# Second layer norm's moments moved to accumulator outputs for the first twelve tiles, with retimed window gathers and early TensorE filler matmuls

A Trainium2 kernel in raw Bass, reviewed for correctness before it was run.

## The reference

~~~python
import numpy as np
import jax
import jax.numpy as jnp
def _softmax(x, axis=-1):
    return jax.nn.softmax(x, axis=axis)
def _gelu(x):
    return jax.nn.gelu(x, approximate=True)
def _silu(x):
    return jax.nn.silu(x)
def _sigmoid(x):
    return jax.nn.sigmoid(x)
def _layernorm(x, axis=-1, eps=1e-05):
    m = jnp.mean(x, axis=axis, keepdims=True)
    v = jnp.var(x, axis=axis, keepdims=True)
    return (x - m) / jnp.sqrt(v + eps)
def _scatter_add(tgt, idx, src, axis=0):
    return tgt.at[idx].add(src)
def _segment_sum(src, seg, n):
    return jax.ops.segment_sum(src, seg, n)
kernel_name = 'mk_flamingo_gated_d1_seqx_r4_b667d5'
def setup_inputs(seed: int=0):
    np.random.seed(seed)
    _w = jnp.asarray
    def _rec_inputs():
        import jax
        import jax.numpy as jnp
        _rk = jax.random.key(seed)
        x = -0.0003929 + 0.9999 * jax.random.normal(jax.random.fold_in(_rk, 1), (4, 512, 256), jnp.float32)
        _lenS = 512 - jax.random.randint(jax.random.fold_in(_rk, 7), (4,), 0, max(1, 512 // 4) + 1, jnp.int32)
        _lenS2 = 1601 - jax.random.randint(jax.random.fold_in(_rk, 8), (4,), 0, max(1, 1601 // 4) + 1, jnp.int32)
        _ctx_1024P = jax.random.normal(jax.random.fold_in(_rk, 11), (4, 16, 256), jnp.float32)
        _ctx_1024c = jax.random.dirichlet(jax.random.fold_in(_rk, 511), 0.3 * jnp.ones((16,), jnp.float32), (4, 1601))
        _ctx_1024t = jnp.einsum('bsk,bkd->bsd', _ctx_1024c, _ctx_1024P)
        _ctx_1024t = _ctx_1024t * jax.lax.rsqrt(jnp.mean(jnp.square(_ctx_1024t)) + 1e-12) * 0.953939
        ctx_1024 = -0.000514642 + 1.00011 * (_ctx_1024t + 0.3 * jax.random.normal(jax.random.fold_in(_rk, 611), (4, 1601, 256), jnp.float32))
        itok_BxS_0_511 = jax.random.randint(jax.random.fold_in(_rk, 12), (4, 512), 0, 128, jnp.int32)
        _g = jax.random.normal(jax.random.fold_in(_rk, 9001), (2, 1), jnp.float32)
        _g = jnp.sign(_g) * jnp.maximum(jnp.abs(_g), 1.0) + (_g == 0) * 1.0
        g_xattn = _g[0]
        g_ffn = _g[1]
        return (x, ctx_1024, itok_BxS_0_511, g_xattn, g_ffn)
    x, ctx_1024, itok_BxS_0_511, g_xattn, g_ffn = _rec_inputs()
    def _L0_xattn_setup():
        import jax, jax.numpy as jnp
        import numpy as np
        Q_DIM = 256
        KV_DIM = 256
        D_ATTN = 256
        N_HEADS = 16
        HDIM = D_ATTN // N_HEADS
        LOOKBACK = 3
        KW = LOOKBACK + 1
        SCALE = HDIM ** (-0.5)
        B, LQ, LKV = (4, 1024, 128)
        def _split_heads(x):
            b, l, _ = x.shape
            return x.reshape(b, l, N_HEADS, HDIM).transpose(0, 2, 1, 3)
        key = jax.random.key(seed)
        ks = jax.random.split(key, 6)
        q = jax.random.normal(ks[0], (B, LQ, Q_DIM), dtype=jnp.float32)
        kv_src = jax.random.normal(ks[1], (B, LKV, KV_DIM), dtype=jnp.float32)
        seg_id = jnp.sort(jax.random.randint(ks[2], (B, LQ), 0, LKV), axis=-1)
        Wq = jax.random.normal(ks[3], (D_ATTN, Q_DIM), dtype=jnp.float32) * Q_DIM ** (-0.5)
        Wkv = jax.random.normal(ks[4], (2 * D_ATTN, KV_DIM), dtype=jnp.float32) * KV_DIM ** (-0.5)
        Wo = jax.random.normal(ks[5], (Q_DIM, D_ATTN), dtype=jnp.float32) * D_ATTN ** (-0.5)
        return {'q': q, 'kv_src': kv_src, 'seg_id': seg_id, 'Wq': Wq, 'Wkv': Wkv, 'Wo': Wo}
    _L0_xattn_all = _L0_xattn_setup()
    _L0_xattn_in = {k: v for k, v in _L0_xattn_all.items() if k in ('Wq', 'Wkv', 'Wo')}
    del _L0_xattn_all
    def _L0_ffn_setup():
        import jax, jax.numpy as jnp
        import numpy as np
        TOP_K = 2
        key = jax.random.key(seed)
        ks = jax.random.split(key, 6)
        B, S, H, F, E = (4, 512, 256, 1024, 8)
        scale = 0.02
        x = jax.random.normal(ks[0], (B, S, H), dtype=jnp.float32)
        gate_w = jax.random.normal(ks[1], (E, H), dtype=jnp.float32) * scale
        w1 = jax.random.normal(ks[2], (E, H, F), dtype=jnp.float32) * scale
        b1 = jnp.zeros((E, F), dtype=jnp.float32)
        w2 = jax.random.normal(ks[3], (E, F, H), dtype=jnp.float32) * scale
        b2 = jnp.zeros((E, H), dtype=jnp.float32)
        return {'x': x, 'gate_w': gate_w, 'w1': w1, 'b1': b1, 'w2': w2, 'b2': b2}
    _L0_ffn_all = _L0_ffn_setup()
    _L0_ffn_in = {k: v for k, v in _L0_ffn_all.items() if k in ('gate_w', 'w1', 'b1', 'w2', 'b2')}
    del _L0_ffn_all
    return {'x': x, 'ctx_1024': ctx_1024, 'itok_BxS_0_511': itok_BxS_0_511, 'g_xattn': g_xattn, 'g_ffn': g_ffn, 'L0_xattn_Wq': _L0_xattn_in['Wq'], 'L0_xattn_Wkv': _L0_xattn_in['Wkv'], 'L0_xattn_Wo': _L0_xattn_in['Wo'], 'L0_ffn_gate_w': _L0_ffn_in['gate_w'], 'L0_ffn_w1': _L0_ffn_in['w1'], 'L0_ffn_b1': _L0_ffn_in['b1'], 'L0_ffn_w2': _L0_ffn_in['w2'], 'L0_ffn_b2': _L0_ffn_in['b2']}
def reference(x, ctx_1024, itok_BxS_0_511, g_xattn, g_ffn, L0_xattn_Wq, L0_xattn_Wkv, L0_xattn_Wo, L0_ffn_gate_w, L0_ffn_w1, L0_ffn_b1, L0_ffn_w2, L0_ffn_b2):
    import jax
    import jax.numpy as jnp
    def _L0_xattn_ref(q, kv_src, seg_id, Wq, Wkv, Wo):
        import jax, jax.numpy as jnp
        import numpy as np
        Q_DIM = 256
        KV_DIM = 256
        D_ATTN = 256
        N_HEADS = 16
        HDIM = D_ATTN // N_HEADS
        LOOKBACK = 3
        KW = LOOKBACK + 1
        SCALE = HDIM ** (-0.5)
        B, LQ, LKV = (4, 1024, 128)
        def _split_heads(x):
            b, l, _ = x.shape
            return x.reshape(b, l, N_HEADS, HDIM).transpose(0, 2, 1, 3)
        b, lq, _ = q.shape
        lkv = kv_src.shape[1]
        qh = _split_heads(q @ Wq.T)
        kv = kv_src @ Wkv.T
        k, v = jnp.split(kv, 2, axis=-1)
        kh = _split_heads(k)
        vh = _split_heads(v)
        offsets = jnp.arange(KW)
        gather = seg_id[:, :, None] - offsets
        neg_mask = gather < 0
        gc = jnp.clip(gather, 0, lkv - 1)
        b_idx = jnp.arange(b)[:, None, None]
        k_sel = kh[b_idx, :, gc].transpose(0, 3, 1, 2, 4)
        v_sel = vh[b_idx, :, gc].transpose(0, 3, 1, 2, 4)
        scores = jnp.einsum('bhqd,bhqkd->bhqk', qh, k_sel) * SCALE
        neg_inf = jnp.finfo(scores.dtype).min
        scores = jnp.where(neg_mask[:, None, :, :], neg_inf, scores)
        probs = jax.nn.softmax(scores, axis=-1)
        out = jnp.einsum('bhqk,bhqkd->bhqd', probs, v_sel)
        out = out.transpose(0, 2, 1, 3).reshape(b, lq, D_ATTN)
        return out @ Wo.T
    def _L0_ffn_ref(x, gate_w, w1, b1, w2, b2):
        import jax, jax.numpy as jnp
        import numpy as np
        TOP_K = 2
        E = gate_w.shape[0]
        gate_logits = jnp.einsum('bsh,eh->bse', x, gate_w)
        gate_probs = jax.nn.softmax(gate_logits, axis=-1)
        top_v, top_i = jax.lax.top_k(gate_probs, TOP_K)
        onehot = jax.nn.one_hot(top_i, E, dtype=x.dtype)
        comb_w = jnp.einsum('bsk,bske->bse', top_v, onehot)
        out = jnp.zeros_like(x)
        for e in range(E):
            h = jax.nn.silu(jnp.einsum('bsh,hf->bsf', x, w1[e]) + b1[e])
            y = jnp.einsum('bsf,fh->bsh', h, w2[e]) + b2[e]
            out = out + y * comb_w[..., e:e + 1]
        return out
    x = x + jnp.tanh(g_xattn[0]) * _L0_xattn_ref(_layernorm(x, axis=-1), ctx_1024, itok_BxS_0_511, L0_xattn_Wq, L0_xattn_Wkv, L0_xattn_Wo)
    x = x + jnp.tanh(g_ffn[0]) * _L0_ffn_ref(_layernorm(x, axis=-1), L0_ffn_gate_w, L0_ffn_w1, L0_ffn_b1, L0_ffn_w2, L0_ffn_b2)
    return x
_drawn_inputs = setup_inputs
def setup_inputs(seed=0):
    import zlib
    import numpy as np
    out = dict(_drawn_inputs(seed))
    spreads = {'L0_ffn_b1': (0.0, 0.8), 'L0_ffn_b2': (0.0, 0.381)}
    factors = {}
    for name, (base, spread) in spreads.items():
        noise = np.random.default_rng([zlib.crc32(name.encode()), seed]).standard_normal(out[name].shape)
        drawn = base * np.exp(spread * noise) if base else spread * noise
        out[name] = jnp.asarray(drawn.astype(out[name].dtype))
    for name, factor in factors.items():
        out[name] = (out[name] * factor).astype(out[name].dtype)
    return out
~~~

## The kernel before

This version passed the check below.

Parts that the change does not touch are left out, as marked.

~~~python
from contextlib import ExitStack, nullcontext
import concourse.bass as bass
from concourse import mybir
P = 128
F32 = mybir.dt.float32
F16 = mybir.dt.float16
BF16 = mybir.dt.bfloat16
I32 = mybir.dt.int32
U8 = mybir.dt.uint8
U32 = mybir.dt.uint32
ALU = mybir.AluOpType
ACT = mybir.ActivationFunctionType
AX_X = mybir.AxisListType.X
HEADS, WIN, TOP_K = 16, 4, 2
EPS = 1e-5
MASKED = -3.0e38
X_SCALE, W_SCALE, H_SCALE = 64.0, 64.0, 4.0
W_UNSCALE = 1.0 / (H_SCALE * W_SCALE) / W_SCALE
def flamingo_layer(nc, x, ctx_in, seg, g_xattn, g_ffn, Wq, Wkv, Wo, gate_w, w1, b1, w2, b2, out):
    B, S, D = x.shape
    CTX = ctx_in.shape[1]
    E, _, F = w1.shape
    T = B * S // P
    TPB = S // P
    HD = D // HEADS
    KC = D // P
    FC = F // P
    NT = T * TOP_K + E - 1
    FULL = T * TOP_K
    N_TOK = B * S
    CHUNKS = CTX // P
    CTX_ROWS = CTX + WIN - 1
    SLOTS, HOME = 8, 4
    LATE = T - 4
    UNITS = 4 * E
    UC = KC * F // 2
    assert TPB == 4 and KC == 2 and FC == 8 and T == 16 and UNITS == 2 * T and D == 256
    XD = D + E
    b2_split = nc.dram_tensor("b2_split", (2, E, D), F16).ap()
    xd = nc.dram_tensor("tokens_split", (N_TOK, XD), F32).ap()
    kv_near = [nc.dram_tensor(f"near_rows_{b}", (P, 2 * D), F32).ap() for b in range(B)]
    kv_all = nc.dram_tensor("all_rows", (B * CTX_ROWS, 2 * D), F32).ap()
# ... lines 43 to 51 left out
    with ExitStack() as ctx:
        def sb(name, shape, dt):
            return ctx.enter_context(nc.sbuf_tensor(name, shape, dt))
        def sem(name):
            return ctx.enter_context(nc.semaphore(name))
# ... lines 57 to 59 left out
        WT = sb("WT", [P, 2, KC, D], F32)
# ... lines 61 to 202 left out
        ps = ctx.enter_context(nc.psum_tensor("ps", [P, 8, 512], F32))
# ... lines 204 to 217 left out
        ps_from = ps[:, 7, 256:512]
        ps_prev = ps[:, 7, 128:256]
        ps_list = ps[:, 7, :]
        ps_tile = ps[:, 3, :]
        kv_bank = [ps[:, i, :] for i in (4, 5, 6, 7)]
        ps_x16 = ps[:, 0, :].bitcast(F16)
        ps_h = [ps[:, 1:3, :].rearrange("p a c -> p (a c)"), ps[:, 3:5, :].rearrange("p a c -> p (a c)")]
        ps_y = [ps[:, 5, :], ps[:, 6, :]]
        names = """unused x_in0 x_in1 x_in2 x_in3 seg_in wkv_in ctx_in0 ctx_in1 wraw_in small_in w_in0 w_in1 consts cast_consts
            seg_f seg_top_ok seg_top_ps segt_ps segt_ok seg_max_ok seg_flag win_ok
            wkvT_ps wkvT_ok0 wkvT_ok1 ctxT_ps ctxT_ok0 ctxT_ok1 kv_ps kv_ok0 kv_ok1 kv_out0 kv_out1 kv_out2 kv_out3
            wT_ps wT_ok small_ps small_T gates_t b2_in b2_hi_ok b2_lo_ok b2_rows_in b2_split_out
            g_ctx g_ctxT_ps g_ctxT g_kv_ps g_kv g_stored
            stats1 aggr1 var1 rstd1_ok shift1_ok xn_ok xnT_ps xnT_ok q_ps sel_in0 sel_in1 sel_in2 sel_in3 sel_in4 sel_in5 sel_in6 sel_in7
            kprod scored masked topped shifted exped summed inverted prob_ok v_ok v_ok_dve aT_ps aT_ok o_ps
            x1_ok stats2 aggr2 var2_ok rstd2_ok shift2_ok x2_ok x2hi_ok xsplit_ok xd_out0 xd_out1 xd_out2 x2T_ps x2T_ok logit_ps logit_ok
            w_hi_ok w_lo_ok out_in
            rt rt_exp rt_ps b2_zeroed row_ps row_ok pad_hot_ok pad_ps pad_ok span_ps span_ok from_ps from_ok prev_ok tables list_ps tile_ps tile_ok prev_ps comb_in
            slot_w_ok gathered0 gathered1 gathered2 gathered3 xT_ps xT_ok h_ps silu_ok hhi_ok hlo_ok y_half y_ps y_low_ok y_ok scattered out_done""".split()
        s = {n: sem(n) for n in names}
        block = ctx.enter_context(nc.Block())
        def wait(eng, name, value):
            if not isinstance(value, int) or value > 0:
                eng.wait_ge(s[name], value)
        def slot(u):
            c = u % SLOTS
            if c < HOME:
                return sel[:, c, :, :]
            spot = 16 + 2 * (c - HOME)
            return w_parts[:, spot:spot + 2, :, :].rearrange("p u a c -> p (u a c)").bitcast(F32)\
                .rearrange("p (j c) -> p j c", j=WIN)
# ... lines 249 to 255 left out
        def logits_at(u):
            return ps_logit[:, 0:E] if u < LATE else ps_late[1][:, 0:E]
        def norm_call(u):
            return u // 2 if u < LATE else u - LATE // 2
        def tile_count(eng):
# ... lines 261 to 289 left out
        def _(sp):
# ... lines 291 to 295 left out
            def tokens_in(b):
                sp.dma_start(xs[:, TPB * b:TPB * b + TPB, :], x_v[:, TPB * b:TPB * b + TPB, :]).then_inc(s[f"x_in{b}"], 16)
            tokens_in(1)
            def chunk(n, done, src, dst):
                sp.dma_start(ctx_g, ctx_rows[bass.ds(src, P), :]).then_inc(s["g_ctx"], 16)
                sp.wait_ge(s["g_kv"], n + 1)
                sp.dma_start(kv_all[bass.ds(dst, P), :], kv_g).then_inc(s["g_stored"], 16)
                wait(sp, "g_stored", done * 16 + 16)
                sp.sem_inc(s["unused"], 1)
            general = flag(sp)
            with sp.If(general > 0):
                with sp.Fori(0, B) as b:
# ... lines 308 to 311 left out
                    for i in range(WIN - 1):
                        sp.dma_start(kv_all[bass.ds(b * CTX_ROWS + (CTX + i), 1), :], kv_g[P - 1:P, :])\
                            .then_inc(s["g_stored"], 16)
                    wait(sp, "g_stored", b * (16 * (CHUNKS + WIN)) + 16 * (CHUNKS + WIN))
                    sp.sem_inc(s["unused"], 1)
            for b in range(B):
# ... lines 318 to 325 left out
            def step(t):
# ... lines 327 to 338 left out
                if added:
                    sp.wait_ge(s["x1_ok"], t - 1)
                    sp.dma_start(out_v[t - 2], xs[:, t - 2, :]).then_inc(s["out_in"], 16)
                if t == 13:
                    for b in range(B):
# ... lines 344 to 361 left out
            tiles = tile_count(sp)
            wait(sp, "scattered", tiles * 16)
            sp.sem_inc(s["unused"], 1)
        @block.gpsimd
        def _(pool):
            pool.memset(ident[:, :], 0.0).then_inc(s["consts"], 1)
            pool.memset(not_ahead[:, :], 0.0).then_inc(s["consts"], 1)
            pool.memset(ones16[:, :], 1.0).then_inc(s["consts"], 1)
            pool.memset(half[:, :], -0.5).then_inc(s["consts"], 1)
            pool.memset(sixteen[:, :], 16.0).then_inc(s["consts"], 1)
# ... lines 372 to 384 left out
            pool.affine_select(out=far_ahead[:, :], in_=far_ahead[:, :], compare_op=ALU.not_equal, fill=4096.0, base=0,
                               pattern=[[-1, P]], channel_multiplier=1).then_inc(s["consts"], 1)
            def first_norms(n, some):
                pool.wait_ge(s["aggr1"], some.stop)
                pool.tensor_scalar(rstd1[:, some], mv1[:, some, 1], EPS, None, ALU.add).then_inc(s["var1"], 1)
                pool.wait_ge(s["var1"], 2 * n - 1)
                pool.tensor_tensor(rstd1[:, some], rstd1[:, some], half[:, some], ALU.pow).then_inc(s["rstd1_ok"], 1)
                pool.wait_ge(s["rstd1_ok"], n)
                pool.tensor_tensor(shift1[:, some], mv1[:, some, 0], rstd1[:, some], ALU.mult).then_inc(s["var1"], 1)
                pool.wait_ge(s["var1"], 2 * n)
                pool.tensor_scalar(shift1[:, some], shift1[:, some], -1.0, None, ALU.mult).then_inc(s["shift1_ok"], 1)
            first_norms(1, slice(0, TPB))
            pool.wait_ge(s["win_ok"], 1)
            general = flag(pool)
            with pool.If(general > 0):
                pool.wait_ge(s["g_stored"], 16 * B * (CHUNKS + WIN))
            def values(u):
                pool.wait_ge(s["prob_ok"], u + 1)
                v = slot(u)[:, :, D:2 * D].rearrange("p j (h d) -> p j h d", d=HD)
                pr = prob[:, u % 2, :, :].rearrange("p j (h o) -> p j h o", o=1).to_broadcast([P, WIN, HEADS, HD])
                pool.tensor_tensor(v, v, pr, ALU.mult).then_inc(s["v_ok"], 1)
            def norms(u, n):
                some, i = slice(u % 4, u % 4 + n), norm_call(u)
                pool.wait_ge(s["aggr2"], u + n)
                wait(pool, "x2_ok", u + n - 4)
                pool.tensor_scalar(var2[:, 0:n], mv2[:, some, 1], EPS, X_SCALE ** -2, ALU.add, ALU.mult)\
                    .then_inc(s["var2_ok"], 1)
                pool.wait_ge(s["var2_ok"], i + 1)
                pool.tensor_tensor(rstd2[:, some], var2[:, 0:n], half[:, 0:n], ALU.pow).then_inc(s["rstd2_ok"], 1)
                pool.wait_ge(s["rstd2_ok"], i + 1)
                for c in range(some.start, some.stop):
                    last = pool.tensor_scalar(shift2[:, c:c + 1], mv2[:, c:c + 1, 0], rstd2[:, c:c + 1], -1.0, ALU.mult,
                                              ALU.mult)
                last.then_inc(s["shift2_ok"], 1)
            def gather(u):
                if u % TPB == 0:
                    pool.wait_ge(s[f"kv_out{u // TPB}"], 16)
                wait(pool, "aT_ps", u - SLOTS + 1)
                window = slot(u).rearrange("p j c -> p (j c)")
                with pool.If(general < 1):
                    pool.indirect_dma_start(window, None, kv_near[u // TPB],
                                            bass.IndirectOffsetOnAxis(win_near[:, u:u + 1], 0))\
                        .then_inc(s[f"sel_in{u % SLOTS}"], 16)
                with pool.Else():
                    pool.indirect_dma_start(window, None, kv_all,
                                            bass.IndirectOffsetOnAxis(win_all[:, u:u + 1], 0))\
                        .then_inc(s[f"sel_in{u % SLOTS}"], 16)
            def remainder(u):
                n, m = u % 2, u % 3
                pool.wait_ge(s["x2hi_ok"], u + 1)
                pool.tensor_tensor(xsplit[:, m, D:2 * D], x2[:, n, :], xsplit[:, m, 0:D], ALU.subtract)\
                    .then_inc(s["xsplit_ok"], 1)
            for u in range(HOME):
                gather(u)
            first_norms(2, slice(TPB, T))
            pool.wait_ge(s["b2_hi_ok"], 1)
            pool.tensor_scalar(b2_raw[:, :], b2_raw[:, :], 16.0, None, ALU.mult).then_inc(s["b2_lo_ok"], 1)
            pool.wait_ge(s["b2_lo_ok"], 1)
            pool.tensor_tensor(b2_lo[:, :], b2_raw[:, :], b2_hi[:, :], ALU.subtract).then_inc(s["b2_lo_ok"], 1)
            for t in range(T - 1):
                if t >= 1:
                    values(t - 1)
                if t >= 4 and t % 2 == 0:
                    norms(t - 4, 2)
                if t + 4 < T:
                    gather(t + 4)
                if 4 <= t < T - 2:
                    remainder(t - 4)
            values(T - 2)
            remainder(T - 6)
            norms(T - 4, 1)
            remainder(T - 5)
            norms(T - 3, 1)
            remainder(T - 4)
            norms(T - 2, 1)
            remainder(T - 3)
            norms(T - 1, 1)
            remainder(T - 2)
            remainder(T - 1)
            pool.wait_ge(s["o_ps"], T)
            pool.memset(b2_wide, 0.0).then_inc(s["b2_zeroed"], 1)
# ... lines 466 to 470 left out
            def moe(q, k, live):
# ... lines 472 to 480 left out
                if live(4):
                    with filled(pool, tiles[0] if tiles else None, q + 4):
                        wait(pool, "slot_w_ok", q + 1)
                        pool.indirect_dma_start(xg[k], None, xd, bass.IndirectOffsetOnAxis(slot_row[:, at(q + 4)], 0))\
                            .then_inc(s[f"gathered{k}"], 16)
                if live(-1):
                    if q == 1:
                        pool.wait_ge(s["out_in"], 16 * T)
                    with filled(pool, tiles[0] if tiles else None, q - 1):
                        wait(pool, "scattered", q * 16 - 16)
                        pool.wait_ge(s["y_ok"], q)
                        pool.indirect_dma_start(out_rows, bass.IndirectOffsetOnAxis(slot_row[:, at(q - 1)], 0),
                                                y_sb[(k + 3) % 4], None, compute_op=ALU.add).then_inc(s["scattered"], 16)
            expert_steps(moe, 4, 1)
            wait(pool, "scattered", tiles[0] * 16)
            pool.sem_inc(s["unused"], 1)
        @block.scalar
        def _(act):
            act.dma_start(ctx0[:, 0, :], ctx_first[:, 0, :]).then_inc(s["ctx_in0"], 16)
            act.dma_start(xs[:, 0:TPB, :], x_v[:, 0:TPB, :]).then_inc(s["x_in0"], 16)
            act.dma_start(gates[:, 0:1], g_xattn.rearrange("(o n) -> o n", o=1).to_broadcast([P, 1]))\
                .then_inc(s["small_in"], 16)
# ... lines 503 to 511 left out
            act.activation(WkvT[:, 0, :], ps[:, 2, :], ACT.Copy).then_inc(s["wkvT_ok0"], 1)
            general = flag(act)
            def chunk(n):
                act.wait_ge(s["g_ctxT_ps"], n + 1)
                act.activation(ctxT_g.rearrange("p k c -> p (k c)"), ps[:, 6, 0:256], ACT.Copy).then_inc(s["g_ctxT"], 1)
                act.wait_ge(s["g_kv_ps"], n + 1)
                act.activation(kv_g, ps[:, 5, :], ACT.Copy).then_inc(s["g_kv"], 1)
            with act.If(general > 0):
                with act.Fori(0, B * (CHUNKS + 1)) as n:
                    chunk(n)
            act.wait_ge(s["kv_ps"], 1)
            act.activation(kv_sb[:, 0, :], kv_bank[0], ACT.Copy).then_inc(s["kv_ok0"], 1)
            def first_x(u):
                act.wait_ge(s["shift1_ok"], 1 if u < TPB else 2)
                wait(act, "xnT_ps", u - 1)
                act.activation(xn[:, u % 2, :], xs[:, u, :], ACT.Identity, scale=rstd1[:, u:u + 1],
                               bias=shift1[:, u:u + 1]).then_inc(s["xn_ok"], 1)
            def first_turned(u):
                act.wait_ge(s["xnT_ps"], u + 1)
                wait(act, "q_ps", u)
                act.activation(xnT[:, :, :].rearrange("p k c -> p (k c)"), ps_t[:, 0:256], ACT.Copy)\
                    .then_inc(s["xnT_ok"], 1)
            def exponentials(t):
                act.wait_ge(s["shifted"], t + 1)
                act.activation(weight[t % 2].rearrange("p j h -> p (j h)"),
                               score[t % 2].rearrange("p j h -> p (j h)"), ACT.Exp,
                               scale=float(HD) ** -0.5).then_inc(s["exped"], 1)
            def attended(u):
                act.wait_ge(s["aT_ps"], u + 1)
                wait(act, "o_ps", u)
                act.activation(aT[:, :, :].rearrange("p k c -> p (k c)"), ps_a[:, 0:256], ACT.Copy)\
                    .then_inc(s["aT_ok"], 1)
            def second_x(u):
                n, c = u % 2, u % 4
                act.wait_ge(s["shift2_ok"], norm_call(u) + 1)
                wait(act, "x2T_ps", u - 1)
                wait(act, "xsplit_ok", u - 1)
                act.activation(x2[:, n, :], xs[:, u, :], ACT.Identity, scale=rstd2[:, c:c + 1],
                               bias=shift2[:, c:c + 1]).then_inc(s["x2_ok"], 1)
            def first_half(u):
                act.wait_ge(s["x2_ok"], u + 1)
                wait(act, f"xd_out{u % 3}", 16 * (u // 3))
                act.activation(xsplit[:, u % 3, 0:D], x2[:, u % 2, :], ACT.Copy).then_inc(s["x2hi_ok"], 1)
            def token_out(u):
                act.wait_ge(s["xsplit_ok"], u + 1)
                act.dma_start(xd_v[u][:, 0:D], xsplit[:, u % 3, :].bitcast(F32)).then_inc(s[f"xd_out{u % 3}"], 16)
            def second_turned(u):
                act.wait_ge(s["x2T_ps"], u + 1)
                wait(act, "logit_ps", u)
                act.activation(x2T[:, :, :].rearrange("p k c -> p (k c)"), turned_at(u), ACT.Copy).then_inc(s["x2T_ok"], 1)
            def logits_kept(u):
                act.wait_ge(s["logit_ps"], u + 1)
                act.activation(logit[:, u, :], logits_at(u), ACT.Copy, scale=1.0 / X_SCALE).then_inc(s["logit_ok"], 1)
            first_x(0)
            act.wait_ge(s["wT_ps"], 1)
# ... lines 567 to 573 left out
            first_x(2)
            first_turned(1)
            act.wait_ge(s["kv_ps"], 4)
            act.activation(kv_sb[:, 3, :], kv_bank[3], ACT.Copy).then_inc(s["kv_ok0"], 1)
            act.wait_ge(s["small_ps"], 1)
            act.activation(gateT[:, :, :].rearrange("p k c -> p (k c)"), ps[:, 3, 0:KC * E], ACT.Copy)\
                .then_inc(s["small_T"], 1)
            act.activation(b1T[:, :], ps[:, 3, 64:64 + E * FC], ACT.Copy).then_inc(s["small_T"], 1)
            act.wait_ge(s["small_in"], 64)
            act.activation(tanh_g[:, :], gates[:, :], ACT.Tanh).then_inc(s["gates_t"], 1)
            act.wait_ge(s["b2_in"], 16)
            act.activation(b2_hi[:, :], b2_raw[:, :], ACT.Copy, scale=16.0).then_inc(s["b2_hi_ok"], 1)
            for t in range(T - 1):
                if t >= 5:
                    token_out(t - 5)
                if t + 3 < T:
                    first_x(t + 3)
                exponentials(t)
                if t >= 4:
                    second_x(t - 4)
                    first_half(t - 4)
                if t >= 1:
                    attended(t - 1)
                if t + 2 < T:
                    first_turned(t + 2)
                if t >= 5:
                    logits_kept(t - 5)
                if t >= 4:
                    second_turned(t - 4)
            logits_kept(T - 6)
            exponentials(T - 1)
# ... lines 605 to 618 left out
            act.wait_ge(s["rt"], RT_SHIFT)
            act.activation(r_ex[:, 0:LATE, :], r_tmp[:, 0:LATE, :], ACT.Exp).then_inc(s["rt_exp"], 1)
            logits_kept(T - 4)
            second_x(T - 2)
# ... lines 623 to 632 left out
            act.wait_ge(s["rt"], RT_SHIFT_LATE)
            act.activation(r_ex[:, LATE:T, :], r_tmp[:, LATE:T, :], ACT.Exp).then_inc(s["rt_exp"], 1)
            for u in (T - 2, T - 1):
                token_out(u)
            act.activation(var2[:, 0:1], half[:, 0:1], ACT.Silu).then_inc(s["unused"], 1)
            act.wait_ge(s["rt"], RT_COMB)
            act.dma_start(xd.rearrange("(t p) d -> p t d", p=P)[:, :, D:XD], r_comb[:, :, :]).then_inc(s["comb_in"], 16)
# ... lines 640 to 655 left out
            def split_weights(u):
                raw, to = unit_places(act, places, u)
                wait(act, "w_lo_ok", u - 1)
                act.activation(part(to, 0), place(raw), ACT.Copy, scale=W_SCALE).then_inc(s["w_hi_ok"], 1)
            act.wait_ge(s["rt"], RT_ORDER)
            for k in range(2):
# ... lines 662 to 664 left out
            def moe(q, k, live):
                if live(0):
                    n = k % 2
                    with filled(act, tiles, q):
                        e = act.value_load(tile_e[0:1, at(q)], min_val=0, max_val=E - 1)
                        biases = b1T[:, bass.ds(e * FC, FC)]
                        for c in range(FC):
                            if c % 4 == 0:
                                act.wait_ge(s["h_ps"], q * 2 + (c // 4 + 1))
                                wait(act, "hlo_ok", q * 2 - 4 + (c // 4 + 1))
                            act.activation(h32[n][:, c * P:c * P + P], ps_h[n][:, c * P:c * P + P], ACT.Silu,
                                           bias=biases[:, c:c + 1], scale=1.0 / (X_SCALE * W_SCALE))\
# ... lines 677 to 679 left out
                if q == 0:
                    act.wait_ge(s["from_ps"], 1)
                    act.activation(e_from[:, :], ps_from[0:E, 0:1], ACT.Copy).then_inc(s["from_ok"], 1)
                    act.wait_ge(s["from_ok"], 1)
                    act.activation(e_prev[:, :], ones16[0:E, :], ACT.Copy, scale=e_from[:, 0:1]).then_inc(s["prev_ok"], 1)
            act.wait_ge(s["rt"], RT_LIST)
            tiles = tile_count(act)
            expert_steps(moe, 2, 0)
        @block.tensor
        def _(pe):
# ... lines 690 to 693 left out
            pe.transpose(ps[0:1, 6, 0:T], seg_top[:, :], ident[0:T, 0:T]).then_inc(s["seg_top_ps"], 1)
            def context_turn(b, bank, first):
                for c in range(KC):
                    mm = pe.transpose(ps[:, bank, first + c * P:first + c * P + P], ctx0[:, b, c * P:c * P + P], ident[:, :])
# ... lines 698 to 737 left out
            def query(u):
                if u == 0:
                    pe.wait_ge(s["wT_ok"], 1)
                pe.wait_ge(s["xnT_ok"], u + 1)
                wait(pe, "kprod", u - 1)
                for c in range(KC):
                    mm = pe.matmul(ps_q[u % 2][:, 0:D], xnT[:, c, :], WqT[:, c, :], start=(c == 0), stop=(c == KC - 1))
                mm.then_inc(s["q_ps"], 1)
            def first_turn(u):
                pe.wait_ge(s["xn_ok"], u + 1)
                wait(pe, "xnT_ok", u)
                for c in range(KC):
                    mm = pe.transpose(ps_t[:, c * P:c * P + P], xn[:, u % 2, c * P:c * P + P], ident[:, :])
                mm.then_inc(s["xnT_ps"], 1)
            def values(u):
                wait(pe, "aT_ok", u)
                for c in range(KC):
                    if u < T - 1:
# ... lines 756 to 762 left out
            def outputs(u):
                pe.wait_ge(s["aT_ok"], u + 1)
                wait(pe, "x1_ok", u)
                for c in range(KC):
                    mm = pe.matmul(ps_o[:, 0:D], aT[:, c, :], WoT[:, c, :], start=(c == 0), stop=(c == KC - 1))
                mm.then_inc(s["o_ps"], 1)
            def second_turn(u):
                pe.wait_ge(s["x2_ok"], u + 1)
                if u < LATE:
                    wait(pe, "logit_ok", u)
                elif u == LATE:
                    pe.wait_ge(s["xnT_ok"], T)
                else:
                    pe.wait_ge(s["x2T_ok"], u)
                for c in range(KC):
                    mm = pe.transpose(turned_at(u)[:, c * P:c * P + P], x2[:, u % 2, c * P:c * P + P], ident[:, :])
                mm.then_inc(s["x2T_ps"], 1)
            def logits(u):
                pe.wait_ge(s["x2T_ok"], u + 1)
                if u == LATE:
                    pe.wait_ge(s["kprod"], T - 1)
                elif u > LATE:
                    pe.wait_ge(s["logit_ok"], u)
                for c in range(KC):
                    mm = pe.matmul(logits_at(u), x2T[:, c, :], gateT[:, c, :], start=(c == 0), stop=(c == KC - 1))
                mm.then_inc(s["logit_ps"], 1)
            first_turn(0)
            query(0)
            pe.wait_ge(s["ctx_in1"], 16)
            context_turn(1, 3, 0)
            context_turn(2, 3, 256).then_inc(s["ctxT_ps"], 1)
            context_turn(3, 2, 0).then_inc(s["ctxT_ps"], 1)
            keys_values(1)
            first_turn(1)
            pe.wait_ge(s["wT_ok"], 2)
            for b in range(2, B):
                keys_values(b)
            pe.wait_ge(s["small_in"], 64)
            for c in range(KC):
                pe.transpose(ps[:, 3, c * E:c * E + E], gate_raw[:, c * P:c * P + P], ident[0:E, 0:E])
            pe.transpose(ps[:, 3, 64:64 + E * FC], b1_raw, ident[0:E * FC, 0:E * FC]).then_inc(s["small_ps"], 1)
            query(1)
            first_turn(2)
            pe.wait_ge(s["small_T"], 2)
            pe.wait_ge(s["kv_ok0"], 3)
            pe.wait_ge(s["kv_ok1"], 1)
            for t in range(1, T - 1):
                query(t + 1)
                values(t - 1)
                if t + 2 < T:
                    first_turn(t + 2)
                if t >= 5:
                    logits(t - 5)
                outputs(t - 1)
                if t >= 4:
                    second_turn(t - 4)
            def spin(n):
                for _ in range(n):
                    pe.matmul(ps[:, 5, 0:2 * P], ones16[:, :], twice[:, :, :], start=True, stop=True)
            logits(T - 6)
            values(T - 2)
            second_turn(T - 5)
            outputs(T - 2)
            values(T - 1)
            second_turn(T - 4)
            logits(T - 5)
            outputs(T - 1)
            logits(T - 4)
            second_turn(T - 3)
            spin(2)
            logits(T - 3)
            second_turn(T - 2)
            spin(2)
            logits(T - 2)
# ... lines 837 to 842 left out
            last = r_cum[:, :, T - 1:T].rearrange("p e o -> p (e o)")
            pe.matmul(ps_members, ones16[:, :], last, start=True, stop=True).then_inc(s["rt_ps"], 1)
            pe.matmul(ps_row, ones16[:, :], last, start=True, stop=False)
            pe.matmul(ps_row, far_ahead[:, :], r_m16[:, 0, :], start=False, stop=False)
            pe.matmul(ps_row, ident16[:, :], row16[:, :], start=False, stop=True).then_inc(s["row_ps"], 1)
            pe.matmul(ps_base, not_ahead[:, :], r_m16[:, :, :], start=True, stop=False)
            pe.matmul(ps_base, ones16[:, :], r_cum[:, :, :].rearrange("p e t -> p t e"), start=False, stop=True)\
# ... lines 850 to 853 left out
            pe.matmul(ps_span[0:E, 1:2], r_first[0:1, :], ident[0:1, 0:1], start=True, stop=False)
            pe.matmul(ps_span[0:E, 1:2], r_tf[0:1, :], ident[0:1, 0:1], start=False, stop=True).then_inc(s["span_ps"], 1)
            def rows_into_list(first, last):
                for n in range(first, last):
                    mm = pe.matmul(ps_list[:, 1:NT + 1], row_hot[:, n // 2, :, n % 2], col_tok[:, n // 2, :, n % 2],
# ... lines 859 to 874 left out
            pe.wait_ge(s["pad_ok"], 1)
            pe.matmul(ps_tile[:, 0:NT], e_pad[:, :], e_new[:, :], start=True, stop=True).then_inc(s["tile_ps"], 1)
            pe.wait_ge(s["rt"], RT_ROWS + 2)
            rows_into_list(16, 24)
# ... lines 879 to 901 left out
            def down_chunk(q, n, c, first, e):
# ... lines 903 to 913 left out
                else:
                    pe.matmul(ps_y[n][:, 0:D], lo, rhi, start=False, stop=False)
                    pe.matmul(sides, hi, both, start=False, stop=True).then_inc(s["y_ps"], 1)
            def turn(q):
                pe.wait_ge(s[f"gathered{q % 4}"], 16 * (q // 4 + 1))
# ... lines 919 to 932 left out
            def moe(q, k, live):
# ... lines 934 to 967 left out
                else:
# ... lines 969 to 975 left out
                    for c in range(FC):
                        if c % 4 == 0:
                            wait(pe, "hlo_ok", q * 2 - 1 + c // 4)
                        if live(1):
                            up_chunk(q + 1, n, c, up_first)
# ... lines 981 to 993 left out
        def _(dve):
# ... lines 995 to 1002 left out
            dve.wait_ge(s["cast_consts"], 4)
            v.tensor_scalar(steps[:, :], iota[:, 0:T], float(P), None, ALU.mult).then_inc(s["cast_consts"], 1)
            v.tensor_tensor(eye[:, :, :], spread_mid(iota[:, 0:E], E),
                            iota[:, 0:E].rearrange("p (e o) -> p e o", o=1).to_broadcast([P, E, E]), ALU.is_equal)\
# ... lines 1007 to 1020 left out
            for j in range(WIN):
                v.tensor_scalar(mask[:, :, j], segt[:, :], float(j), MASKED, ALU.is_lt, ALU.mult)
            v.tensor_scalar(win_f[:, :], segt[:, :], float(1 - WIN), 0.0, ALU.add, ALU.max).then_inc(s["segt_ok"], 1)
            dve.wait_ge(s["segt_ok"], 2)
            v.tensor_scalar(win_near[:, :], win_f[:, :], float(P - WIN), None, ALU.min)
            for b in range(B):
                last = v.tensor_scalar(win_all[:, TPB * b:TPB * b + TPB], win_f[:, TPB * b:TPB * b + TPB],
                                       float(CTX - 1), float(b * CTX_ROWS), ALU.min, ALU.add)
            last.then_inc(s["win_ok"], 1)
            dve.wait_ge(s["seg_top_ps"], 1)
            v.tensor_reduce(seg_max[:, :], ps[0:1, 6, 0:T], AX_X, ALU.max).then_inc(s["seg_max_ok"], 1)
            dve.wait_ge(s["seg_max_ok"], 1)
            v.tensor_scalar(general_i[:, :], seg_max[:, :], float(P), None, ALU.is_ge).then_inc(s["seg_flag"], 1)
            dve.wait_ge(s["wkvT_ps"], 1)
            v.tensor_copy(WkvT[:, 1, :], ps[:, 3, :]).then_inc(s["wkvT_ok1"], 1)
            def first_norm(b):
                dve.wait_ge(s[f"x_in{b}"], 16)
                for t in range(TPB * b, TPB * b + TPB):
                    v.bn_stats(st1[:, t, :], xs[:, t, :]).then_inc(s["stats1"], 1)
                for t in range(TPB * b, TPB * b + TPB):
                    dve.wait_ge(s["stats1"], t + 1)
# ... lines 1042 to 1052 left out
            def step(t):
                now, added = tiles_in(t, 0, -2)
                c, n = t % SLOTS, t % 2
                if now:
# ... lines 1057 to 1066 left out
                    m = mask[:, t, :].rearrange("p (j o) -> p j o", o=1).to_broadcast([P, WIN, HEADS])
                    v.tensor_tensor(score[n], score[n], m, ALU.add).then_inc(s["masked"], 1)
                    dve.wait_ge(s["masked"], t + 1)
                    v.tensor_reduce(top[:, :], score[n].rearrange("p j h -> p h j"), AX_X, ALU.max)\
                        .then_inc(s["topped"], 1)
                    dve.wait_ge(s["topped"], t + 1)
                    v.tensor_tensor(score[n], score[n], spread_mid(top[:, :], WIN), ALU.subtract)\
                        .then_inc(s["shifted"], 1)
                if added:
                    residual(t - 2)
                if now:
                    dve.wait_ge(s["exped"], t + 1)
                    wait(dve, "v_ok", t - 1)
                    v.tensor_reduce(den[:, :], weight[n].rearrange("p j h -> p h j"), AX_X, ALU.add)\
                        .then_inc(s["summed"], 1)
                    dve.wait_ge(s["summed"], t + 1)
                    v.reciprocal(rden[:, :], den[:, :]).then_inc(s["inverted"], 1)
                    dve.wait_ge(s["inverted"], t + 1)
                    v.tensor_tensor(prob[:, n, :, :], weight[n], spread_mid(rden[:, :], WIN), ALU.mult)\
                        .then_inc(s["prob_ok"], 1)
                if added:
                    second_moments(t - 2)
            def residual(u):
                if u == 0:
                    dve.wait_ge(s["gates_t"], 1)
                dve.wait_ge(s["o_ps"], u + 1)
                row = xs[:, u, :]
                v.scalar_tensor_tensor(out=row, in0=ps_o[:, 0:D], scalar=tanh_g[:, 0:1], in1=row,
                                       op0=ALU.mult, op1=ALU.add).then_inc(s["x1_ok"], 1)
                dve.wait_ge(s["x1_ok"], u + 1)
                v.bn_stats(st2[:, :], row).then_inc(s["stats2"], 1)
            def second_moments(u):
                dve.wait_ge(s["stats2"], u + 1)
                wait(dve, "shift2_ok", norm_call(u - 4) + 1 if u >= 4 else 0)
                v.bn_aggr(mv2[:, u % 4, :], st2[:, :]).then_inc(s["aggr2"], 1)
            for t in range(T):
                step(t)
            dve.wait_ge(s["prob_ok"], T)
            for c in range(KC):
                part_v = slot(T - 1)[:, :, D + c * P:D + c * P + P].rearrange("p j (h d) -> p j h d", d=HD)
                pr = prob[:, (T - 1) % 2, :, c * HEADS // 2:c * HEADS // 2 + HEADS // 2]\
                    .rearrange("p j (h o) -> p j h o", o=1).to_broadcast([P, WIN, HEADS // 2, HD])
                v.tensor_tensor(part_v, part_v, pr, ALU.mult).then_inc(s["v_ok_dve"], 1)
            residual(T - 2)
            second_moments(T - 2)
            v.tensor_scalar(gate2[:, :], tanh_g[:, 1:2], W_UNSCALE * W_SCALE, None, ALU.mult)
            done = [0]
            def link(ins):
                done[0] += 1
# ... lines 1116 to 1119 left out
            experts = iota[:, 0:E]
            def shifted_logits(some):
                dve.wait_ge(s["logit_ok"], some.stop)
                link(v.tensor_reduce(r_mx[:, some], logit[:, some, :], AX_X, ALU.max))
                link(v.tensor_tensor(r_tmp[:, some, :], logit[:, some, :], by_expert(r_mx[:, some]), ALU.subtract))
            def choose(some, part):
                n = some.stop - some.start
                dve.wait_ge(s["rt_exp"], part + 1)
# ... lines 1128 to 1300 left out
RT_SHIFT, RT_SHIFT_LATE, RT_CUM, RT_COMB, RT_FIRST, RT_HOT, RT_ROWS, RT_ORDER = 2, 12, 21, 22, 29, 34, 39, 45
RT_SLOT, RT_LIST, RT_PREV, RT_PLACES = 49, 52, 56, 57
TURN_AT = 2
TABLES = 3
_INS = ["x", "ctx_1024", "itok_BxS_0_511", "g_xattn", "g_ffn", "L0_xattn_Wq", "L0_xattn_Wkv", "L0_xattn_Wo",
        "L0_ffn_gate_w", "L0_ffn_w1", "L0_ffn_b1", "L0_ffn_w2", "L0_ffn_b2"]
def kernel(**inputs):
# ... lines 1308 to 1313 left out
    for name in _INS:
        a = _np.ascontiguousarray(inputs[name])
        arrays[f"in_{name}"] = a
        args.append(nc.dram_tensor(f"in_{name}", a.shape, _mybir.dt.from_np(a.dtype), kind="ExternalInput").ap())
    shape = inputs["x"].shape
    args.append(nc.dram_tensor("out_0", shape, _mybir.dt.float32, kind="ExternalOutput").ap())
# ... lines 1320 to 1323 left out
~~~

## The change

For tiles below LATE, the residual add on the Vector engine also emits the row sum. A ScalarE Square pass then emits D^3 times the variance, so `bn_stats` and `bn_aggr` leave the busy Vector engine. The GpSimd norm step rescales these raw moments, and the last four tiles keep the old path. The first window gathers are spread differently over the early trips. Filler matmuls into PSUM bank 4 keep TensorE active around the first attention tiles.

~~~diff
--- before.py
+++ after.py
@@ -229,9 +229,9 @@
             wT_ps wT_ok small_ps small_T gates_t b2_in b2_hi_ok b2_lo_ok b2_rows_in b2_split_out
             g_ctx g_ctxT_ps g_ctxT g_kv_ps g_kv g_stored
             stats1 aggr1 var1 rstd1_ok shift1_ok xn_ok xnT_ps xnT_ok q_ps sel_in0 sel_in1 sel_in2 sel_in3 sel_in4 sel_in5 sel_in6 sel_in7
             kprod scored masked topped shifted exped summed inverted prob_ok v_ok v_ok_dve aT_ps aT_ok o_ps
-            x1_ok stats2 aggr2 var2_ok rstd2_ok shift2_ok x2_ok x2hi_ok xsplit_ok xd_out0 xd_out1 xd_out2 x2T_ps x2T_ok logit_ps logit_ok
+            x1_ok squared stats2 aggr2 var2_ok rstd2_ok shift2_ok x2_ok x2hi_ok xsplit_ok xd_out0 xd_out1 xd_out2 x2T_ps x2T_ok logit_ps logit_ok
             w_hi_ok w_lo_ok out_in
             rt rt_exp rt_ps b2_zeroed row_ps row_ok pad_hot_ok pad_ps pad_ok span_ps span_ok from_ps from_ok prev_ok tables list_ps tile_ps tile_ok prev_ps comb_in
             slot_w_ok gathered0 gathered1 gathered2 gathered3 xT_ps xT_ok h_ps silu_ok hhi_ok hlo_ok y_half y_ps y_low_ok y_ok scattered out_done""".split()
         s = {n: sem(n) for n in names}
@@ -404,18 +404,23 @@
                 pr = prob[:, u % 2, :, :].rearrange("p j (h o) -> p j h o", o=1).to_broadcast([P, WIN, HEADS, HD])
                 pool.tensor_tensor(v, v, pr, ALU.mult).then_inc(s["v_ok"], 1)
             def norms(u, n):
                 some, i = slice(u % 4, u % 4 + n), norm_call(u)
-                pool.wait_ge(s["aggr2"], u + n)
                 wait(pool, "x2_ok", u + n - 4)
-                pool.tensor_scalar(var2[:, 0:n], mv2[:, some, 1], EPS, X_SCALE ** -2, ALU.add, ALU.mult)\
-                    .then_inc(s["var2_ok"], 1)
+                if u < LATE:
+                    pool.wait_ge(s["squared"], u + n)
+                    pool.tensor_scalar(var2[:, 0:n], mv2[:, some, 1], X_SCALE ** -2 / D ** 3, X_SCALE ** -2 * EPS,
+                                       ALU.mult, ALU.add).then_inc(s["var2_ok"], 1)
+                else:
+                    pool.wait_ge(s["aggr2"], u + n - LATE)
+                    pool.tensor_scalar(var2[:, 0:n], mv2[:, some, 1], EPS, X_SCALE ** -2, ALU.add, ALU.mult)\
+                        .then_inc(s["var2_ok"], 1)
                 pool.wait_ge(s["var2_ok"], i + 1)
                 pool.tensor_tensor(rstd2[:, some], var2[:, 0:n], half[:, 0:n], ALU.pow).then_inc(s["rstd2_ok"], 1)
                 pool.wait_ge(s["rstd2_ok"], i + 1)
                 for c in range(some.start, some.stop):
-                    last = pool.tensor_scalar(shift2[:, c:c + 1], mv2[:, c:c + 1, 0], rstd2[:, c:c + 1], -1.0, ALU.mult,
-                                              ALU.mult)
+                    last = pool.tensor_scalar(shift2[:, c:c + 1], mv2[:, c:c + 1, 0], rstd2[:, c:c + 1],
+                                              -1.0 / D if u < LATE else -1.0, ALU.mult, ALU.mult)
                 last.then_inc(s["shift2_ok"], 1)
             def gather(u):
                 if u % TPB == 0:
                     pool.wait_ge(s[f"kv_out{u // TPB}"], 16)
@@ -445,10 +450,10 @@
                 if t >= 1:
                     values(t - 1)
                 if t >= 4 and t % 2 == 0:
                     norms(t - 4, 2)
-                if t + 4 < T:
-                    gather(t + 4)
+                for u in ((), (4,), (5,), (6, 7))[t] if t < 4 else (t + 4,) if t + 4 < T else ():
+                    gather(u)
                 if 4 <= t < T - 2:
                     remainder(t - 4)
             values(T - 2)
             remainder(T - 6)
@@ -523,8 +528,9 @@
             act.activation(kv_sb[:, 0, :], kv_bank[0], ACT.Copy).then_inc(s["kv_ok0"], 1)
             def first_x(u):
                 act.wait_ge(s["shift1_ok"], 1 if u < TPB else 2)
                 wait(act, "xnT_ps", u - 1)
+                wait(act, "squared", u - 5)
                 act.activation(xn[:, u % 2, :], xs[:, u, :], ACT.Identity, scale=rstd1[:, u:u + 1],
                                bias=shift1[:, u:u + 1]).then_inc(s["xn_ok"], 1)
             def first_turned(u):
                 act.wait_ge(s["xnT_ps"], u + 1)
@@ -540,8 +546,16 @@
                 act.wait_ge(s["aT_ps"], u + 1)
                 wait(act, "o_ps", u)
                 act.activation(aT[:, :, :].rearrange("p k c -> p (k c)"), ps_a[:, 0:256], ACT.Copy)\
                     .then_inc(s["aT_ok"], 1)
+            def squares(u):
+                n, turned = (u % 2, u + 5) if u < T - 6 else (0, T - 1)
+                act.wait_ge(s["x1_ok"], u + 1)
+                act.wait_ge(s["xnT_ps"], turned)
+                if u == T - 5:
+                    act.wait_ge(s["squared"], u)
+                act.activation(xn[:, n, :], xs[:, u, :], ACT.Square, scale=-float(D), bias=mv2[:, u % 4, 0:1],
+                               accum_out=mv2[:, u % 4, 1:2]).then_inc(s["squared"], 1)
             def second_x(u):
                 n, c = u % 2, u % 4
                 act.wait_ge(s["shift2_ok"], norm_call(u) + 1)
                 wait(act, "x2T_ps", u - 1)
@@ -585,8 +599,10 @@
             act.activation(b2_hi[:, :], b2_raw[:, :], ACT.Copy, scale=16.0).then_inc(s["b2_hi_ok"], 1)
             for t in range(T - 1):
                 if t >= 5:
                     token_out(t - 5)
+                if 3 <= t < LATE + 3:
+                    squares(t - 3)
                 if t + 3 < T:
                     first_x(t + 3)
                 exponentials(t)
                 if t >= 4:
@@ -785,8 +801,11 @@
                     pe.wait_ge(s["logit_ok"], u)
                 for c in range(KC):
                     mm = pe.matmul(logits_at(u), x2T[:, c, :], gateT[:, c, :], start=(c == 0), stop=(c == KC - 1))
                 mm.then_inc(s["logit_ps"], 1)
+            def spin(n, bank=5):
+                for _ in range(n):
+                    pe.matmul(ps[:, bank, 0:2 * P], ones16[:, :], twice[:, :, :], start=True, stop=True)
             first_turn(0)
             query(0)
             pe.wait_ge(s["ctx_in1"], 16)
             context_turn(1, 3, 0)
@@ -806,20 +825,21 @@
             pe.wait_ge(s["small_T"], 2)
             pe.wait_ge(s["kv_ok0"], 3)
             pe.wait_ge(s["kv_ok1"], 1)
             for t in range(1, T - 1):
+                if t == 1:
+                    spin(10, 4)
                 query(t + 1)
+                if t == 1:
+                    spin(10, 4)
                 values(t - 1)
                 if t + 2 < T:
                     first_turn(t + 2)
                 if t >= 5:
                     logits(t - 5)
                 outputs(t - 1)
                 if t >= 4:
                     second_turn(t - 4)
-            def spin(n):
-                for _ in range(n):
-                    pe.matmul(ps[:, 5, 0:2 * P], ones16[:, :], twice[:, :, :], start=True, stop=True)
             logits(T - 6)
             values(T - 2)
             second_turn(T - 5)
             outputs(T - 2)
@@ -1083,22 +1103,27 @@
                     v.reciprocal(rden[:, :], den[:, :]).then_inc(s["inverted"], 1)
                     dve.wait_ge(s["inverted"], t + 1)
                     v.tensor_tensor(prob[:, n, :, :], weight[n], spread_mid(rden[:, :], WIN), ALU.mult)\
                         .then_inc(s["prob_ok"], 1)
-                if added:
+                if added and t - 2 >= LATE:
                     second_moments(t - 2)
             def residual(u):
                 if u == 0:
                     dve.wait_ge(s["gates_t"], 1)
                 dve.wait_ge(s["o_ps"], u + 1)
                 row = xs[:, u, :]
-                v.scalar_tensor_tensor(out=row, in0=ps_o[:, 0:D], scalar=tanh_g[:, 0:1], in1=row,
-                                       op0=ALU.mult, op1=ALU.add).then_inc(s["x1_ok"], 1)
-                dve.wait_ge(s["x1_ok"], u + 1)
-                v.bn_stats(st2[:, :], row).then_inc(s["stats2"], 1)
+                if u < LATE:
+                    wait(dve, "shift2_ok", norm_call(u - 4) + 1 if u >= 4 else 0)
+                    v.scalar_tensor_tensor(out=row, in0=ps_o[:, 0:D], scalar=tanh_g[:, 0:1], in1=row, op0=ALU.mult,
+                                           op1=ALU.add, accum_out=mv2[:, u % 4, 0:1]).then_inc(s["x1_ok"], 1)
+                else:
+                    v.scalar_tensor_tensor(out=row, in0=ps_o[:, 0:D], scalar=tanh_g[:, 0:1], in1=row, op0=ALU.mult,
+                                           op1=ALU.add).then_inc(s["x1_ok"], 1)
+                    dve.wait_ge(s["x1_ok"], u + 1)
+                    v.bn_stats(st2[:, :], row).then_inc(s["stats2"], 1)
             def second_moments(u):
-                dve.wait_ge(s["stats2"], u + 1)
-                wait(dve, "shift2_ok", norm_call(u - 4) + 1 if u >= 4 else 0)
+                dve.wait_ge(s["stats2"], u + 1 - LATE)
+                wait(dve, "shift2_ok", norm_call(u - 4) + 1)
                 v.bn_aggr(mv2[:, u % 4, :], st2[:, :]).then_inc(s["aggr2"], 1)
             for t in range(T):
                 step(t)
             dve.wait_ge(s["prob_ok"], T)
~~~

## The check

The check is the build for the chip, then a run in the instruction-level simulator with its race detector on. The run must end, and the outputs must be finite and agree with the reference within bounds. The ways it can end:

A. it passes
B. a data race: two accesses to the same memory (SBUF, PSUM or DRAM) that nothing orders, a PSUM bank conflict among them
C. a semaphore race: a wait that different increments can meet, or an increment or clear that is not ordered with a wait and can change what the wait sees
D. deadlock or hang: instructions wait on each other for ever, whether the build finds the cycle, the simulator stops, or the run times out
E. NaN or inf turns up in an output or on the way
F. wrong values: finite, but they differ from the reference by more than the check allows
G. a read of memory that was never written or still holds another tile's data, or an access out of bounds
H. the build refuses the kernel: no space, an operand or instruction that the hardware rules do not allow, or a check of the builder such as low-precision accumulation
I. the chip stops the program with an error

## The review, before the run

**mv2.** Column 0 of slot `u % 4` is now written by `residual(u)` through `accum_out`, and column 1 by `squares(u)`. GpSimd `norms` reads both.
- Write to read: `squares` waits `x1_ok >= u + 1`, and `norms` waits `squared >= u + n`. That covers the DVE write transitively.
- Reuse: `residual(u)` waits `shift2_ok >= norm_call(u - 4) + 1` from u = 4. Column 1's next write follows through `x1_ok`.
- Hand-over: tile 12's `bn_aggr` waits `shift2_ok >= 5`, which is the `norms(8, 2)` call that read slot 0. Safe.

**Counts.**
- `squares` runs for t = 3..14, giving u = 0..11 and 12 increments. `norms` runs for u = 0, 2, .., 10 with n = 2, and its largest wait is 12.
- Late waits on `aggr2` are 1..4, and on `stats2` also 1..4, because `bn_stats` now runs only for u = 12..15. This assumes tile 15, whose call is not shown, uses the same helpers.
- The name list grows to about 140 semaphores against the 256 on the core, of which some are reserved.

**xn as scratch.**
- In trip t, `squares(t-3)` writes buffer `(t+1) % 2`, which last held `first_x(t+1)`. Its reader is `first_turn(t+1)`, and the wait is `xnT_ps >= u + 5 = t + 2`. Exact.
- `first_x(t+3)` takes the same buffer and waits `squared >= t - 2`, which is that very `squares`.
- For u = 10 and 11, buffer 0 last held tile 14 and the wait is 15. Tile 15 sits untouched in buffer 1. The overwrite by u = 11 is held by `act.wait_ge(s["squared"], u)`.

**Deadlock.**
- `norms(t-4, 2)` on GpSimd now needs ScalarE trip t. That trip's `token_out(t-5)` needs only `remainder(t-5)`, from GpSimd trip t-1.
- `squares(t-3)` needs `residual(t-3)`, from DVE step t-1, and `first_turn(t+1)`, from PE trip t-1. It comes before `second_x(t-4)`, which needs that `norms`.
- The new `shift2_ok` wait of `residual(u)`, in DVE step u+2, is for GpSimd trip u at the latest. That trip needs ScalarE trip u and DVE step u-1. No cycle.
- At the end, `norms(10, 2)` meets `squares(11)` in trip 14, ahead of `second_x(10)`.

**Gathers.** The new schedule issues 4, 5, then 6 and 7, then t+4, so every tile from 4 to 15 is gathered once. `gather(4)` still performs the `kv_out1` wait before 5, 6 and 7. Each comes before the DVE step that needs it, and later slot reuse still waits on `aT_ps`.

**Filler matmuls, the place of least trust.**
- Bank 4 is `kv_bank[0]`. It is drained before the loop: PE waits `kv_ok0 >= 3` and `kv_ok1 >= 1`.
- The Trainium skill, PSUM — Partial Sum Buffer, says a write by one engine and an access by another in the same bank and quadrant collide even at disjoint columns. So `ps_q` and `ps_t` must not be in bank 4; their definitions are not shown.
- The `context_turn` calls printed after `first_turn(0)` and `query(0)`, and the key/value traffic, fill banks 2 to 7. That points to low banks for both. `ps_a` and `ps_o` have not been written when the first spins run, and any later use begins on PE itself.
- `twice` must be written this early. Its writer is not shown. A constant from the setup phase on GpSimd is ordered through `shift1_ok` and `xn_ok`, and one from DVE through `kv_ok1`.

**Numerics.**
- Square of `-D*x + sum` is `D^2 (x-mean)^2`, and its row sum is `D^3 var`. The factor `X_SCALE ** -2 / D ** 3` with `X_SCALE ** -2 * EPS` gives the old `var2`.
- `shift2` uses `-1.0 / D` on the sum. The late branch keeps `-1.0`.
- Scratch values near 1e6 fit, since `xn` is transposed with `ident` into an fp32 bank and is therefore fp32.

**Operands.** The residual has one PSUM input, and both accumulator outputs are `[P, 1]`. The accumulated reduction is a sum. The Trainium skill, VectorE: DVE Perf Modes, treats such an op as a main instruction plus an accumulator read; `x1_ok` must follow the second, which the builder should arrange.

Chances: A 0.75, B 0.08, C 0.02, D 0.04, E 0.01, F 0.03, G 0.03, H 0.03, I 0.01.

Forecast: A.

## The result

The version passed the check. It also gave the right result on a Trainium2 chip.

## An earlier try

An earlier version of this change failed with a data race:

~~~text
RaceCondition: Single-core race (core 0)
WRITE(xn) without proper synchronization with prior op WRITE(xn) which is Activation instruction #31, but this WRITE is only synchronized with Activation instructions through #30.
Prior Instruction I-1856 : ACT Activation wait:S[xnT_ps]>=4 out=[dt.float32@xn_set+256:[[512, 128], [1, 256]]] in=[dt.float32@xs_set+1280:[[4096, 128], [1, 256]], dt.float32@shift1_set+5:[[16, 128], [1, 1]], dt.float32@rstd1_set+5:[[16, 128], [1, 1]], 0] func=ActivationFunctionType.Identity  update:S[xn_ok]++1
Current Instruction I-1867 : ACT Activation wait:S[xnT_ps]>=2 out=[dt.float32@xn_set+256:[[512, 128], [1, 256]], dt.float32@mv2_set+1:[[8, 128], [1, 1]]] in=[dt.float32@xs_set:[[4096, 128], [1, 256]], dt.float32@mv2_set:[[8, 128], [1, 1]], -256, 0] func=ActivationFunctionType.Square  update:S[squared]++1
~~~

From that version to this one:

~~~diff
--- before.py
+++ after.py
@@ -523,39 +523,42 @@
                 act.activation(kv_g, ps[:, 5, :], ACT.Copy).then_inc(s["g_kv"], 1)
             with act.If(general > 0):
                 with act.Fori(0, B * (CHUNKS + 1)) as n:
                     chunk(n)
             act.wait_ge(s["kv_ps"], 1)
             act.activation(kv_sb[:, 0, :], kv_bank[0], ACT.Copy).then_inc(s["kv_ok0"], 1)
             def first_x(u):
                 act.wait_ge(s["shift1_ok"], 1 if u < TPB else 2)
                 wait(act, "xnT_ps", u - 1)
+                wait(act, "squared", u - 5)
                 act.activation(xn[:, u % 2, :], xs[:, u, :], ACT.Identity, scale=rstd1[:, u:u + 1],
                                bias=shift1[:, u:u + 1]).then_inc(s["xn_ok"], 1)
             def first_turned(u):
                 act.wait_ge(s["xnT_ps"], u + 1)
                 wait(act, "q_ps", u)
                 act.activation(xnT[:, :, :].rearrange("p k c -> p (k c)"), ps_t[:, 0:256], ACT.Copy)\
                     .then_inc(s["xnT_ok"], 1)
             def exponentials(t):
                 act.wait_ge(s["shifted"], t + 1)
                 act.activation(weight[t % 2].rearrange("p j h -> p (j h)"),
                                score[t % 2].rearrange("p j h -> p (j h)"), ACT.Exp,
                                scale=float(HD) ** -0.5).then_inc(s["exped"], 1)
             def attended(u):
                 act.wait_ge(s["aT_ps"], u + 1)
                 wait(act, "o_ps", u)
                 act.activation(aT[:, :, :].rearrange("p k c -> p (k c)"), ps_a[:, 0:256], ACT.Copy)\
                     .then_inc(s["aT_ok"], 1)
             def squares(u):
-                n = (u + 3) % 2 if u + 3 <= LATE else 0
+                n, turned = (u % 2, u + 5) if u < T - 6 else (0, T - 1)
                 act.wait_ge(s["x1_ok"], u + 1)
-                act.wait_ge(s["xnT_ps"], u + 2 if u + 3 <= LATE else T - 1)
+                act.wait_ge(s["xnT_ps"], turned)
+                if u == T - 5:
+                    act.wait_ge(s["squared"], u)
                 act.activation(xn[:, n, :], xs[:, u, :], ACT.Square, scale=-float(D), bias=mv2[:, u % 4, 0:1],
                                accum_out=mv2[:, u % 4, 1:2]).then_inc(s["squared"], 1)
             def second_x(u):
                 n, c = u % 2, u % 4
                 act.wait_ge(s["shift2_ok"], norm_call(u) + 1)
                 wait(act, "x2T_ps", u - 1)
                 wait(act, "xsplit_ok", u - 1)
                 act.activation(x2[:, n, :], xs[:, u, :], ACT.Identity, scale=rstd2[:, c:c + 1],
                                bias=shift2[:, c:c + 1]).then_inc(s["x2_ok"], 1)
~~~

## Which parts matter

Each of these was run through the same check:

- the change without its part at lines 1087 to 1100 (from `if added:`) of the kernel before: failed with a data race ("RaceCondition: Single-core race (core 0) / READ(mv2) without proper synchronization with prior op WRITE(mv2) which is DVE instruction #88, but this READ is only synchronized with DVE instructions through #83. / Prior Instruction I-13273 : DVE BNStatsAggregate wait:S[stats2]>=1 out=[dt.float32@mv2_set:[[8, 128], [1, 2]]] in=[dt.float32@st2_set:[[6, 128], [1, 6]]]  update:S[aggr2]++1")

## Why

**`xn` as scratch for the squares.** This is the place where the change has been seen to break. ScalarE writes the Square output into `xn`, a two-buffer tile that TensorE still reads through `first_turn`.

In the earlier try, `n = (u + 3) % 2` sent `squares(0)` to buffer 1 with the wait `xnT_ps >= 2`. The prior write in the report reads `xs_set+1280`, which is 5 × 256. It is therefore `first_x(5)`, issued in ScalarE trip 2, and `squares(0)` follows in trip 3. A count of 2 covers the turns of tiles 0 and 1 only, and the `xnT_ps >= 5` that `first_turned(4)` waits for on ScalarE in trip 2 reaches no further than tile 4. Nothing ordered the new write after the tile-5 write, nor after `first_turn(5)`, which reads that buffer.

The present version picks the other buffer: `n, turned = (u % 2, u + 5) if u < T - 6 else (0, T - 1)`.
- `squares(0)` writes buffer 0, which last held tile 4, and waits for five turns, tiles 0 to 4. In general the buffer last held tile u + 4, and `u + 5` is exactly its turn.
- The next owner is `first_x(u + 6)`, later in the same trip. `wait(act, "squared", u - 5)` makes `first_x(6)` wait for one square and `first_x(15)` for ten.
- For u = 10 and 11 both writes go to buffer 0. Its tile 14 is turned once `xnT_ps` reaches 15, and tile 15 lies in buffer 1. The second write is held by `act.wait_ge(s["squared"], u)` with u = 11.

A wait of `u + 4` would not by itself cover tile u + 4; `first_turned(u + 4)`, one trip earlier on ScalarE, also waits for `xnT_ps >= u + 5`, so choosing the right buffer is what matters most here. Dropping the `squared` wait in `first_x` would leave two ScalarE writes to one buffer unordered, the kind of pair the earlier report names. That was not run alone.

**`mv2`.** `residual(u)` writes column 0 with the same instruction that raises `x1_ok`, and `squares` waits `x1_ok >= u + 1` before using it as `bias`. GpSimd waits on `squared`, so both columns are covered.

The run without the Vector part shows that this depends on the producer. There `bn_aggr` wrote `mv2` at DVE #88, and the unordered read was synchronised only through #83. That fits a reader tied to `x1_ok` rather than `aggr2`; the report does not print the reading instruction. Reuse of a slot is ordered by the `shift2_ok` wait, now placed before the accumulating residual.

**Counts.** `3 <= t < LATE + 3` gives twelve squares, and the largest early wait in `norms` is 10 + 2 = 12. The late path raises `stats2` and `aggr2` four times, and their waits are lowered by `LATE`.

**No cycle.** GpSimd trip t, for even t from 4, waits for `squares(t-3)`, which stands in ScalarE trip t ahead of `second_x(t-4)`. That square needs `residual(t-3)` from DVE step t-1 and at most `first_turn(t+1)` from TensorE trip t-1. Each of these holders stands in an earlier trip or, like the square itself, ahead of `second_x(t-4)` in the same one.

**Numbers.** The square of `sum - D*x`, summed over D elements, is D³ times the variance. The factor `X_SCALE ** -2 / D ** 3` with `X_SCALE ** -2 * EPS` restores the old `var2`, and `-1.0 / D` turns the sum into minus the mean. The sum is subtracted before squaring, so no difference of two large moments is taken. Keeping `-1.0 / D` for late tiles would shrink their shift by 256 (not run).

**Not settled.** The filler matmuls in bank 4 follow `kv_ok0 >= 3`, which covers the copy out of `kv_bank[0]`. Whether a neighbour shares that bank, and when `twice` is written, depends on lines left out. Only the pass and the chip run cover them. No run isolates the new gather order.

## On a chip

The version also gave the right result on a Trainium2 chip, but one right run does not cover every timing. The Trainium skill, VectorE: DVE Perf Modes, counts a Vector op with an accumulator output as two instructions, so `x1_ok` must rise after the second. That page gives no such count for ScalarE, where `squared` must likewise rise after its accumulator output is written. The simulator pass and the chip result agree with both, and nothing shown tests either alone.

## The review in hindsight

The forecast was right. The deciding step is the `xn` trace: in trip t the buffer "last held `first_x(t+1)`", its reader is `first_turn(t+1)`, and the wait is `xnT_ps >= u + 5 = t + 2`. The same arithmetic on the earlier try gives tile 5 against a wait of 2, which is the reported race. The review also closed the other half, the `squared` wait in `first_x`, and the last two squares that share buffer 0.

The run without the Vector part bears on its `mv2` chain through `x1_ok`: with `bn_aggr` still the producer, a read of `mv2` was unordered.

The review called the filler matmuls the place of least trust, largely because of definitions left out, which was fair for this version. The earlier failure lay in the scratch buffer, which the review had already closed with numbers.

## What to carry to other kernels

When a buffer with a live rotation is borrowed as scratch, compute for each trip which item it last held, who still reads that item, and which count that reader's signal reaches once it has read it, and check that a wait for that count stands before the scratch write. Then order the next regular write after the scratch write, even on the same engine, because the race detector reported two unsynchronised writes by one engine. When a value moves to a new producing instruction, check that every reader's waits or drains, directly or through a chain, reach as far as this very instruction.
